# A change to a kernel

A Trainium2 kernel in raw Bass. Each change is traced through the code before it is run; then its result is given, and at the end why.

## The inputs

The reference program's inputs, by name, type and shape:

~~~text
L0_attn_x: float32 [32, 256, 128]
L0_attn_wq: float32 [128, 1024]
L0_attn_wk_down: float32 [128, 64]
L0_attn_wv_down: float32 [128, 64]
L0_attn_wk_up: float32 [32, 128]
L0_attn_wv_up: float32 [32, 128]
L0_attn_wo: float32 [1024, 128]
L0_ffn_switch_w: float32 [128, 8]
L0_ffn_switch_b: float32 [8]
L0_ffn_w1: float32 [8, 128, 512]
L0_ffn_b1: float32 [8, 512]
L0_ffn_w2: float32 [8, 512, 128]
L0_ffn_b2: float32 [8, 128]
L1_attn_w_qkv: float32 [384, 128]
L1_attn_w_out: float32 [128, 128]
L1_attn_b_out: float32 [128]
L1_ffn_w_gate: int32 [384, 128]
L1_ffn_w_up: int32 [384, 128]
L1_ffn_w_down: int32 [128, 384]
L2_attn_ln_gamma: float32 [128]
L2_attn_ln_beta: float32 [128]
L2_attn_W_in: float32 [128, 512]
L2_attn_b_in: float32 [512]
L2_attn_conv_w: float32 [256, 3]
L2_attn_conv_b: float32 [256]
L2_attn_W_delta: float32 [256, 256]
L2_attn_b_delta: float32 [256]
L2_attn_W_out: float32 [256, 128]
L2_attn_b_out: float32 [128]
L2_ffn_W1: float32 [8, 512, 128]
L2_ffn_b1: float32 [8, 512]
L2_ffn_W2: float32 [8, 128, 512]
L2_ffn_b2: float32 [8, 128]
L3_attn_w_in: float32 [256, 128]
L3_attn_b_in: float32 [256]
L3_attn_w_a: float32 [128, 1, 32]
L3_attn_b_a: float32 [128]
L3_attn_w_b: float32 [128, 1, 32]
L3_attn_b_b: float32 [128]
L3_attn_w_out: float32 [128, 256]
L3_attn_b_out: float32 [128]
L3_ffn_wqkv: float32 [2, 128, 1536]
L3_ffn_q_scale: float32 [2, 64]
L3_ffn_k_scale: float32 [2, 64]
L3_ffn_wo: float32 [2, 512, 128]
L3_ffn_ln_g: float32 [2, 128]
L3_ffn_ln_b: float32 [2, 128]
L3_ffn_w1: float32 [2, 128, 682]
L3_ffn_b1: float32 [2, 682]
L3_ffn_w2: float32 [2, 341, 128]
L3_ffn_b2: float32 [2, 128]
~~~

## The kernel

This version passes the check below. Parts that the changes do not touch are left out, as marked.

~~~python
from contextlib import ExitStack
import numpy as np
import concourse.bass as bass
from concourse import mybir
# ... lines 5 to 10 stand in the diff
P = 128
B, T = 32, 256
N = B * T
C = 512
ROUNDS = N // (2 * C)
PAIRS = B // 2
EPS = 1e-5
NEG = -3.0e38
PRIME = 64
HEADS, N_KV, LAT = 8, 2, 32
# ... lines 21 to 27 left out
QKV = 3 * HEADS * DH
BLK = 32
class Step:
    def __init__(self, sem, by):
        self.sem, self.by, self.base, self.per = sem, by, by * PRIME, 0
        self.inc = (sem, by)
    def at(self, i, n=0):
        first = self.base + (n + 1) * self.by
        return (self.sem, i * (self.per * self.by) + first)
class Stage:
    def __init__(self, rounds, early=(), **per):
        self.rounds, self.early, self.per = rounds, early, per
    def __enter__(self):
        for name, per in self.per.items():
            STEPS[name].per = per
            STEPS[name].base += (name in self.early) * per * STEPS[name].by
    def __exit__(self, *_):
        for name, per in self.per.items():
            STEPS[name].base += self.rounds * per * STEPS[name].by
            STEPS[name].per = 0
STEPS = {}
NUMBER = []
# ... lines 50 to 59 stand in the diff
def cols(i, u, width, parts=2):
    return bass.ds(i * (parts * width) + u * width, width)
def build(nc, a, out):
    ctx = ExitStack()
    with ctx:
        def keep(name, shape, dt=F32):
            return ctx.enter_context(nc.sbuf_tensor(name, shape, dt))
        STEPS.clear()
        NUMBER.clear()
        for n in COMPUTE:
            STEPS[n] = Step(ctx.enter_context(nc.semaphore(n)), 1)
        for n in MOVES:
            STEPS[n] = Step(ctx.enter_context(nc.semaphore(n)), 16)
        for n in POOL_MOVES:
            STEPS[n] = Step(ctx.enter_context(nc.semaphore(n)), 16)
            STEPS[n].base = 0
        m = {
            "x": keep("x_res", [P, N]),
            "xn": keep("xn", [P, N + T]),
            "s": keep("s_branch", [P, N]),
            "ident": keep("ident", [P, P]),
            "mean": keep("mean_matrix", [P, P]),
            "causal": keep("causal", [P, 2, T]),
            "band": keep("band", [P, 2, T]),
            "eps": keep("eps", [P, 1]),
            "half": keep("minus_half", [P, 16]),
        }
        ps = ctx.enter_context(nc.psum_tensor("banks", [P, 8, C], F32))
        start(nc, m, a)
        layer_norm(nc, ps, m, m["x"], m["xn"])
        latent_attention(nc, ps, m, a)
        experts(nc, ps, m, a)
        layer_norm(nc, ps, m, m["x"], m["xn"])
        linear_attention(nc, ps, m, a)
        integer_ffn(nc, ps, m, a)
        layer_norm(nc, ps, m, m["x"], m["xn"])
        layer_norm(nc, ps, m, m["xn"], m["s"], (a["L2_attn_ln_gamma"], a["L2_attn_ln_beta"]))
        scan_mixer(nc, ps, m, a)
        grouped_ffn(nc, ps, m, a)
        layer_norm(nc, ps, m, m["x"], m["xn"])
# ... lines 100 to 106 left out
def on_chip(nc, mem):
    NUMBER.append(len(NUMBER))
    return lambda name, *shape, dt=F32: mem.enter_context(nc.sbuf_tensor(f"{name}_{NUMBER[-1]}", list(shape), dt))
def bank(ps, n, *shape):
    size = int(np.prod(shape))
    v = ps[:, n, 0:size]
    if len(shape) == 1:
        return v
    names = "abc"[:len(shape)]
    return v.rearrange(f"p ({' '.join(names)}) -> p {' '.join(names)}", **dict(zip(names[1:], shape[1:])))
def start(nc, m, a):
    S = STEPS
    with nc.Block() as block:
        @block.sync
        def _(sp):
            for step in [step for step in S.values() if step.base]:
                sp.sem_inc(step.sem, step.base)
        @block.gpsimd
        def _(pool):
            pool.memset(m["ident"][:], 0.0).then_inc(S["g1"].sem, 1)
# ... lines 127 to 135 left out
            for qb in range(2):
                pool.affine_select(out=m["causal"][:, qb, :], in_=m["causal"][:, qb, :], compare_op=ALU.is_ge,
                                   fill=NEG, base=qb * P, pattern=[[-1, T]], channel_multiplier=1)
                last = pool.affine_select(out=m["band"][:, qb, :], in_=m["band"][:, qb, :], compare_op=ALU.is_ge,
# ... lines 140 to 148 left out
    S = STEPS
    with nc.Block() as block:
        @block.sync
        def _(sp):
            for dst, src in pairs:
                sp.dma_start(dst, src).then_inc(S["loaded"].sem, 16)
            sp.wait_ge(S["loaded"].sem, S["loaded"].base + 16 * len(pairs))
# ... lines 156 to 159 left out
    S = STEPS
# ... lines 161 to 163 left out
        with Stage(R, silu=2, weighed=2, added=2), nc.Block() as block:
            @block.scalar
            def _(act):
                act.preload_act_table_set("silu_and_others")
                with act.Fori(0, R) as i:
                    for u in range(2):
                        act.wait_ge(*S["added"].at(i, u - 2))
                        act.wait_ge(S["first"].sem, PRIME)
                        act.activation(gate[:, u], m["xn"][:, cols(i, u, C)], ACT.Silu).then_inc(*S["silu"].inc)
            @block.vector
            def _(dve):
                with dve.Fori(0, R) as i:
                    for u in range(2):
                        add_gated(dve, m, gate, i, u)
            @block.sync
            def _(sp):
                with sp.Fori(0, R) as i:
                    for u in range(2):
                        sp.wait_ge(*S["added"].at(i, u))
                        sp.wait_ge(S["first"].sem, PRIME)
                        sp.dma_start(out[:, cols(i, u, C)], m["x"][:, cols(i, u, C)]).then_inc(S["stored"].sem, 16)
                sp.wait_ge(S["stored"].sem, 16 * (PRIME + 2 * R))
def add_gated(dve, m, gate, i, u):
    S = STEPS
# ... lines 188 to 192 left out
def layer_norm(nc, ps, m, src, dst, affine=None, shifted=False):
    S, W = STEPS, 4
    R = N // (W * C)
    with ExitStack() as mem:
        buf = on_chip(nc, mem)
# ... lines 198 to 206 left out
        with Stage(R, mean=W, centered=W, squared=W, variance=W, logged=W, deviation=W, scaled=W, normed=W,
                   copied=W), nc.Block() as block:
            @block.gpsimd
            def _(pool):
                if shifted:
                    pool.memset(hs[:], 0.0).then_inc(S["first"].sem, 1)
                    pool.wait_ge(S["first"].sem, S["first"].base + 1)
                    with pool.Fori(0, R) as i:
                        for u in range(W):
                            shift_in(pool, hs[:, u], src, i, u, C, S["centered"].at(i, u - W), W)
# ... lines 217 to 272 left out
def shift_in(pool, dst, src, i, u, width, free, parts=2, first=None):
    S = STEPS
    seqs = width // T
    pool.wait_ge(*free)
    pool.wait_ge(S["first"].sem, PRIME)
    for b in range(seqs):
        at = (i * (parts * width) + u * width if first is None else first) + b * T
        pool.tensor_copy(dst[0:64, b, :], src[0:64, bass.ds(at, T)])
        last = pool.tensor_copy(dst[64:128, b, 1:T], src[64:128, bass.ds(at, T - 1)])
    last.then_inc(*S["copied"].inc)
UNITS = [(u, qb, par, pp) for u in range(2) for qb in range(2) for par in range(2) for pp in range(2)]
TURN, MIX = 2, 4
STEPS_T = MIX + 19
def heads_of(pp, par):
    return [(a, 2 * pp + a, 2 * (2 * pp + a) + par) for a in range(2)]
def pass_over(eng, name, n, count):
    if count:
        eng.wait_ge(*STEPS[name].at(-1, n - 1))
        eng.sem_inc(STEPS[name].sem, count)
def first_ones(eng, name, events, made, make, first=0):
    skipped = 0
    for n, x in enumerate(events):
        if made(x):
            pass_over(eng, name, first + n - skipped, skipped)
            skipped = 0
            make(x)
        else:
            skipped += 1
    pass_over(eng, name, first + len(events) - skipped, skipped)
class Core:
    def __init__(self, nc, ps, m, mem, mask, scale, dv, k_tile, v_at):
        buf = on_chip(nc, mem)
        self.ps, self.m, self.mask, self.scale, self.dv, self.k_tile, self.v_at = ps, m, mask, scale, dv, k_tile, v_at
        self.tiles = 4 if dv == DH else 2
        self.qt = buf("qt", P, 2, 4, T)
        self.kt = buf("kt", P, 2, self.tiles, T)
        self.v = buf("v_tok", P, 2, 2, HEADS * DH if dv == DH else N_KV * LAT)
        self.pr = buf("probs", P, 4, 2, T)
        self.nm = buf("minus_max", P, 4, 2)
        self.pt = buf("probs_t", P, 2, C)
        self.sums = buf("row_sums", P, 2, 2, HEADS)
        self.rs = buf("inv_sums", P, 2, 2, HEADS)
        self.o = buf("attended_tok", P, 2, HEADS * dv)
    def pe_step(self, pe, i, t, ready):
        S, ps = STEPS, self.ps
        if t < 16:
            u, qb, par, pp = UNITS[t]
            rows, nk = slice(64 * par, 64 * par + 64), P * (qb + 1)
# ... lines 321 to 329 left out
        if 0 <= n < 16:
            u, qb, par, pp = UNITS[n]
# ... lines 332 to 337 left out
            mm.then_inc(*S["turned"].inc)
        n = t - MIX
        if 0 <= n < 16:
            u, qb, par, pp = UNITS[n]
            pe.wait_ge(*S["turned_sb"].at(i, n))
            if n % 4 == 0:
                pe.wait_ge(*S["attended"].at(i, n // 4 - 2))
# ... lines 345 to 350 left out
            mm.then_inc(*S["mixed"].inc)
    def act_step(self, act, i, t):
        S, ps = STEPS, self.ps
        if t < 16:
            u, qb, par, pp = UNITS[t]
            nk = P * (qb + 1)
            act.wait_ge(*S["rowmax"].at(i, t))
            if t % 4 == 0:
                act.wait_ge(*S["attended"].at(i, t // 4 - 4))
            for a, tile, head in heads_of(pp, par):
                scores = self.pr[:, t % 4, a, 0:nk]
                last = act.activation(scores, scores, ACT.Exp, bias=self.nm[:, t % 4, a:a + 1],
                                      accum_out=self.sums[:, u, qb, head:head + 1])
            last.then_inc(*S["exps"].inc)
        n = t - TURN
        if 0 <= n < 16:
            qb = UNITS[n][1]
            act.wait_ge(*S["turned"].at(i, n))
            act.wait_ge(*S["mixed"].at(i, n - 2))
            nk = P * (qb + 1)
            act.activation(self.pt[:, n % 2].rearrange("p (a k) -> p a k", a=2)[:, :, 0:nk],
                           bank(ps, 2 + n % 2, 2, T)[:, :, 0:nk], ACT.Copy).then_inc(*S["turned_sb"].inc)
    def dve_step(self, dve, i, t):
        S, ps = STEPS, self.ps
        if t < 16:
            u, qb, par, pp = UNITS[t]
            nk = P * (qb + 1)
            dve.wait_ge(*S["scores"].at(i, t))
            dve.wait_ge(*S["turned"].at(i, t - 4))
            dve.scalar_tensor_tensor(self.pr[:, t % 4, :, 0:nk], bank(ps, t % 2, 2, T)[:, :, 0:nk], self.scale,
                                     self.mask[:, qb:qb + 1, 0:nk].to_broadcast([P, 2, nk]), ALU.mult, ALU.add)\
                .then_inc(*S["masked"].inc)
            dve.wait_ge(*S["masked"].at(i, t))
            dve.tensor_reduce(self.nm[:, t % 4, :], self.pr[:, t % 4, :, 0:nk], AX.X, ALU.max, negate=True)\
                .then_inc(*S["rowmax"].inc)
        n = t - MIX - 1
        if 0 <= n < 16 and n % 4 == 3:
            u, qb = UNITS[n][0:2]
            dve.wait_ge(*S["mixed"].at(i, n))
            dve.reciprocal(self.rs[:, u, qb], self.sums[:, u, qb]).then_inc(*S["rowsum"].inc)
            dve.wait_ge(*S["rowsum"].at(i, n // 4))
            dve.wait_ge(*S["projected"].at(*self.o_read(i, n // 4)))
            dve.tensor_tensor(self.o[:, qb].rearrange("p (h d) -> p h d", h=HEADS),
                              bank(ps, 4 + qb, HEADS, self.dv),
# ... lines 395 to 414 stand in the diff
                    pe.matmul(ps[:, 0, h * LAT:(h + 1) * LAT], wqt[:, h], wkut[:], start=True, stop=True)
                for h in range(HEADS):
                    mm = pe.matmul(ps[32 * (h % 4):32 * (h % 4) + 32, 1, (h // 4) * P:(h // 4 + 1) * P], wvut[:],
                                   wo[:, h], start=True, stop=True)
# ... lines 419 to 529 stand in the diff
        sorted_x = nc.dram_tensor("sorted_x", [(TILES + 8) * P, P], F32).ap()
        sorted_y = nc.dram_tensor("sorted_y", [TILES * P, P], F32).ap()
        up_w, down_w = buf("w1b1", P, EXPERTS, FF0 + FT0), buf("w2b2", P, EXPERTS, FF0 + P)
        sw, sb = buf("switch_w", P, EXPERTS), buf("switch_b", P, EXPERTS)
        r = {"lg": buf("logits", P, TOK, EXPERTS), "prob": buf("prob", P, TOK), "zeros": buf("zero_rows", P, 8, P),
             "pos": buf("row_of_token", P, TOK, dt=U32), "tile": buf("expert_of_tile", P, TILES + 8, dt=I32)}
        load(nc, [(up_w[:, e, 0:FF0], a["L0_ffn_w1"][e]) for e in range(EXPERTS)]
             + [(down_w[:, e, 0:FF0].rearrange("p (f d) -> p f d", d=P),
# ... lines 538 to 546 left out
def tile_rows(dram, first, count):
    return dram[:].rearrange("(t p) d -> p t d", p=P)[:, bass.ds(first, count), :]
def router_logits(nc, ps, m, r, sw, sb, sorted_x):
    S, R = STEPS, ROUNDS
    with ExitStack() as mem:
        xf = on_chip(nc, mem)("xf", P, 2, C)
        copied = ["copied", "normed"]
        with Stage(R, copied=1, normed=1, projected=2, v1=2), nc.Block() as block:
            @block.gpsimd
            def _(pool):
                pool.memset(r["zeros"][:], 0.0).then_inc(S["g5"].sem, 1)
                pool.wait_ge(S["g5"].sem, S["g5"].base + 1)
                for k in range(TILES // 8 + 1):
                    pool.dma_start(tile_rows(sorted_x, 8 * k, 8), r["zeros"][:]).then_inc(*S[f"moved{k % 2}"].inc)
                with pool.Fori(0, R) as i:
                    pool.wait_ge(*S["projected"].at(i, -2))
                    pool.wait_ge(S["first"].sem, PRIME)
                    pool.tensor_copy(xf[:, 0], m["xn"][:, cols(i, 0, C)]).then_inc(*S["copied"].inc)
            @block.scalar
            def _(act):
                with act.Fori(0, R) as i:
                    act.wait_ge(*S["projected"].at(i, -1))
                    act.wait_ge(S["first"].sem, PRIME)
                    act.activation(xf[:, 1], m["xn"][:, cols(i, 1, C)], ACT.Copy).then_inc(*S["normed"].inc)
            @block.tensor
            def _(pe):
                with pe.Fori(0, R) as i:
                    for u in range(2):
                        pe.wait_ge(*S[copied[u]].at(i, 0))
                        pe.wait_ge(*S["v1"].at(i, u - 2))
                        for k in range(4):
                            mm = pe.matmul(ps[:, u, 8 * k:8 * k + 8], xf[:, u, k * P:(k + 1) * P], sw[:],
                                           start=True, stop=True)
                        mm.then_inc(*S["projected"].inc)
            @block.vector
            def _(dve):
                with dve.Fori(0, R) as i:
                    for u in range(2):
                        dve.wait_ge(*S["projected"].at(i, u))
                        dve.tensor_tensor(r["lg"][:, bass.ds(i * 8 + 4 * u, 4), :], bank(ps, u, 4, EXPERTS),
                                          sb[:].unsqueeze(1).to_broadcast([P, 4, EXPERTS]), ALU.add)\
                            .then_inc(*S["v1"].inc)
# ... lines 589 to 591 left out
def route(nc, ps, r):
    S = STEPS
    E = EXPERTS
    with ExitStack() as mem:
        buf = on_chip(nc, mem)
# ... lines 597 to 599 left out
        before, ones = buf("before", P, P), buf("ones", P, E * TOK)
        mx, oh, ex, big = buf("top", P, TOK), buf("chosen", P, TOK, E), buf("ex", P, TOK, E), buf("first_top", P, TOK)
        cnt, cum, pos = buf("count", P, E, TOK), buf("cum_count", P, E, TOK), buf("pos", P, E, TOK)
        ends, tiles, rows, adj = buf("row_ends", P, E + 1), buf("tile_ends", P, E + 1), buf("rows", P, E), buf("adj", P, E)
# ... lines 604 to 607 left out
        with Stage(1, v1=25, a1=1, m1=1), nc.Block() as block:
# ... lines 609 to 622 left out
            def _(pe):
                pe.wait_ge(S["g5"].sem, S["g5"].base + 2)
                pe.wait_ge(*S["v1"].at(0, 4))
                flat = oh[:].rearrange("p k e -> p (k e)")
                pe.matmul(ps[:, 2, :], before[:], flat, start=True, stop=True)
                pe.matmul(ps[:, 3, :], ones[:, 0:P], flat, start=True, stop=True).then_inc(*S["m1"].inc)
            @block.scalar
            def _(act):
                act.wait_ge(*S["v1"].at(0, 1))
                act.activation(ex[:], lg[:], ACT.Exp).then_inc(*S["a1"].inc)
# ... lines 633 to 694 left out
def scatter_tokens(nc, ps, m, r, sorted_x):
    S, R = STEPS, ROUNDS
    with ExitStack() as mem:
        buf = on_chip(nc, mem)
        xf, rows, idx = buf("xf", P, 2, C), buf("token_rows", P, 2, C), buf("row_idx", P, 2, 4, dt=U32)
        with Stage(R, copied=2, turned=2, turned_sb=2, g1=2, g2=2, moved0=4, moved1=4), nc.Block() as block:
            @block.scalar
            def _(act):
                with act.Fori(0, R) as i:
                    for u in range(2):
                        act.wait_ge(*S["turned"].at(i, u - 2))
                        act.wait_ge(S["first"].sem, PRIME)
                        act.activation(xf[:, u], m["xn"][:, cols(i, u, C)], ACT.Copy).then_inc(*S["copied"].inc)
            @block.tensor
            def _(pe):
                with pe.Fori(0, R) as i:
                    for u in range(2):
                        pe.wait_ge(*S["copied"].at(i, u))
                        pe.wait_ge(*S["turned_sb"].at(i, u - 2))
                        for k in range(4):
                            mm = pe.transpose(ps[:, u, k * P:(k + 1) * P], xf[:, u, k * P:(k + 1) * P], m["ident"][:])
                        mm.then_inc(*S["turned"].inc)
            @block.vector
            def _(dve):
                with dve.Fori(0, R) as i:
                    for u in range(2):
                        dve.wait_ge(*S["turned"].at(i, u))
                        dve.wait_ge(*S[f"moved{u}"].at(i, -1))
                        dve.tensor_copy(rows[:, u], ps[:, u]).then_inc(*S["turned_sb"].inc)
# ... lines 724 to 730 left out
                        pool.wait_ge(S["first"].sem, PRIME)
# ... lines 732 to 734 left out
                        pool.sem_inc(S["g2"].sem, 1)
# ... lines 736 to 742 left out
    S = STEPS
    R, LAG = TILES // 8, 2
    with ExitStack() as mem:
        buf = on_chip(nc, mem)
# ... lines 747 to 749 left out
        with Stage(R, made, turned=2, copied=2, up=8, gated=8, act_a=8, down=8, added=8, g1=8, g2=8, fetched0=1,
                   fetched1=1, stored0=1, stored1=1), nc.Block() as block:
# ... lines 752 to 758 left out
                        sp.wait_ge(S["first"].sem, PRIME)
                        sp.dma_start(tile_rows(sorted_y, i * 8 + 4 * u, 4), ys[:, u]).then_inc(*S[f"stored{u}"].inc)
                        sp.wait_ge(*S["turned"].at(i, u - 1))
                        sp.wait_ge(S["first"].sem, PRIME)
# ... lines 763 to 801 left out
            def _(pool):
                with pool.Fori(0, R) as i:
                    for n in range(8):
                        e = pool.value_load(r["tile"][0:1, bass.ds(i * 8 + n, 1)], min_val=0, max_val=EXPERTS - 1)
                        pool.wait_ge(*S["added"].at(i, n - 4))
                        pool.wait_ge(S["first"].sem, PRIME)
                        pool.tensor_copy(w2[:, n % 4], down_w[:, bass.ds(e, 1), :].rearrange("p a b -> p (a b)"))\
                            .then_inc(*S["g2"].inc)
# ... lines 810 to 813 left out
                act.wait_ge(S["first"].sem, PRIME)
# ... lines 815 to 829 left out
                dve.tensor_copy(xt[:, 1 - event], ps[:, 0]).then_inc(*S["copied"].inc)
# ... lines 831 to 834 left out
                dve.tensor_copy(xt[:, 0], ps[:, 0]).then_inc(*S["copied"].inc)
# ... lines 836 to 855 left out
    S, R = STEPS, ROUNDS
    with ExitStack() as mem:
        buf = on_chip(nc, mem)
        yg, idx, gate = buf("rows_got", P, 2, 4, P), buf("row_idx", P, 2, 4, dt=U32), buf("gate", P, 2, C)
        with Stage(R, g1=2, g2=2, moved0=4, moved1=4, v1=2, silu=2, turned=2, weighed=2, added=2), \
# ... lines 861 to 866 left out
                        pool.wait_ge(S["first"].sem, PRIME)
# ... lines 868 to 870 left out
                        pool.sem_inc(S["g2"].sem, 1)
# ... lines 872 to 876 left out
            def _(act):
                act.preload_act_table_set("silu_and_others")
                with act.Fori(0, R) as i:
                    for u in range(2):
                        act.wait_ge(*S["v1"].at(i, u))
                        act.activation(yg[:, u], yg[:, u], ACT.Silu).then_inc(*S["silu"].inc)
            @block.tensor
            def _(pe):
                with pe.Fori(0, R) as i:
                    for u in range(2):
                        pe.wait_ge(*S["silu"].at(i, u))
                        pe.wait_ge(*S["weighed"].at(i, u - 2))
                        for k in range(4):
                            mm = pe.transpose(ps[:, u, k * P:(k + 1) * P], yg[:, u, k], m["ident"][:])
                        mm.then_inc(*S["turned"].inc)
# ... lines 892 to 906 left out
def linear_attention(nc, ps, m, a):
    S = STEPS
    with ExitStack() as mem:
        buf = on_chip(nc, mem)
        wq, wout, bout, blocks = buf("wqkv1", P, 3 * P), buf("wout1", P, P), buf("bout1", P, 1), buf("blocks", P, P)
        xf, ks, kx, kp = buf("xf", P, 2, T), buf("k_min", P, 2, 2, P), buf("k_exp", P, 2, 2, P), buf("k_phi", P, 2, 2, P)
        va = buf("v_one", P, 2, 2, P + 1)
        qs, qx, qp = buf("q_min", P, 2, T), buf("q_exp", P, 2, T), buf("q_phi", P, 2, T)
        kv, kd = buf("kv_heads", P, 2, P), buf("k_heads", P, 2, P)
        z, y = buf("z_inv", P, 2, T), buf("y1", P, 2, T)
        load(nc, [(wq[:], a["L1_attn_w_qkv"]), (wout[:], a["L1_attn_w_out"]), (bout[:], column(a["L1_attn_b_out"]))])
        with Stage(PAIRS, copied=2, projected=2, m1=2, m2=2, m3=2, m4=2, v1=2, v2=2, v3=2, v4=2, v5=2, v6=2, v7=2,
# ... lines 919 to 935 left out
                        pool.wait_ge(S["first"].sem, PRIME)
                        pool.tensor_copy(xf[:, u], m["xn"][:, cols(i, u, T)]).then_inc(*S["copied"].inc)
# ... lines 938 to 985 left out
                        act.wait_ge(S["first"].sem, PRIME)
# ... lines 987 to 989 left out
            def _(dve):
                dve.wait_ge(S["g5"].sem, S["g5"].base + 3)
                with dve.Fori(0, PAIRS) as i:
                    for u in range(2):
                        k_ps = bank(ps, u, 2, 2, P)[:, :, 0]
# ... lines 995 to 1000 left out
                    for u in range(2):
                        k_ps = bank(ps, u, 2, 2, P)[:, :, 0]
# ... lines 1003 to 1024 left out
def integer_ffn(nc, ps, m, a):
    S, R = STEPS, ROUNDS
    FT = HID1 // P
    with ExitStack() as mem:
        buf = on_chip(nc, mem)
# ... lines 1030 to 1035 left out
        with Stage(R, up=2 * FT, act_a=2 * FT, gated=2 * FT, m1=2 * FT, silu=2, weighed=2, added=2), nc.Block() as block:
# ... lines 1037 to 1083 left out
def scan_mixer(nc, ps, m, a):
    S, R = STEPS, ROUNDS
    IT = INNER // P
    with ExitStack() as mem:
        buf = on_chip(nc, mem)
# ... lines 1089 to 1107 left out
        def rounds(eng, mine, front, turn):
# ... lines 1109 to 1119 left out
        with Stage(R, FRONT, m4=2, v7=4, v8=4, v9=4, added=2, **{n: 4 for n in FRONT}), nc.Block() as block:
# ... lines 1121 to 1154 left out
            def _(act):
                act.preload_act_table_set("sigmoid_and_others")
                act.wait_ge(S["g5"].sem, S["g5"].base + 1)
                def front(i, k):
                    for q in range(IT):
# ... lines 1160 to 1162 left out
                        act.activation(vp[:, slot(k, q), :, TAPS2 - 1:], bank(ps, q, 2, T), ACT.Identity,
                                       bias=bin_[:, q:q + 1]).then_inc(*S["a1"].inc)
# ... lines 1165 to 1191 left out
                        pool.tensor_tensor(bb[:, h], val[:, h], bb[:, h], ALU.subtract).then_inc(*S["g2"].inc)
# ... lines 1193 to 1253 left out
def grouped_ffn(nc, ps, m, a):
    S = STEPS
    R = GROUPS // 2
    IT = INTER // P
    with ExitStack() as mem:
        buf = on_chip(nc, mem)
# ... lines 1260 to 1263 left out
        with Stage(R, fetched0=4, fetched1=4, m1=2, v1=2, m2=4, silu=4, weighed=4, added=4), nc.Block() as block:
# ... lines 1265 to 1276 left out
                            sp.wait_ge(S["first"].sem, PRIME)
# ... lines 1278 to 1298 left out
            def _(act):
                act.preload_act_table_set("silu_and_others")
                with act.Fori(0, R) as i:
                    for k in range(4):
                        act.wait_ge(*S["m2"].at(i, k))
                        act.wait_ge(*S["added"].at(i, k - 2))
                        act.activation(gate[:, k % 2], ps[:, 2 + k % 2, :], ACT.Silu, bias=bc[:, k // 2:k // 2 + 1])\
                            .then_inc(*S["silu"].inc)
# ... lines 1307 to 1322 left out
    S = STEPS
# ... lines 1324 to 1327 left out
        buf = on_chip(nc, mem)
# ... lines 1329 to 1335 left out
            def _(dve):
                dve.memset(toep[:, 0], 0.0)
                dve.memset(zt[:], 0.0).then_inc(S["g5"].sem, 1)
            @block.gpsimd
            def _(pool):
                pool.memset(toep[:, 1], 0.0).then_inc(S["g5"].sem, 1)
# ... lines 1342 to 1345 left out
        W = 3 * BLK
# ... lines 1347 to 1355 left out
        with Stage(R, m1=8, a1=8, v1=8, m2=8, v2=8, a2=4, v3=4, v4=8, m3=4, a3=4), nc.Block() as block:
# ... lines 1357 to 1394 left out
                        act.wait_ge(S["first"].sem, PRIME)
# ... lines 1396 to 1430 left out
    S = STEPS
    QW = HEADS * DH
    with ExitStack() as mem:
        buf = on_chip(nc, mem)
# ... lines 1435 to 1437 left out
        st, tw, ot = buf("qk_rot", P, 2, 2 * QW), buf("qk_cross", P, 2, 2 * QW), buf("ot", P, 4, T)
        ss, rn = buf("sumsq", P, 2, 16), buf("rnorm", P, 2, 16)
        core = Core(nc, ps, m, mem, m["band"], 8.0, DH, lambda tile: tile, lambda head: head * DH)
# ... lines 1441 to 1443 left out
        when = {t: [] for t in range(STEPS_T)}
        for first, r in ((0, 2), (10, 0)):
# ... lines 1446 to 1458 left out
        order = [x for t in range(STEPS_T) for x in when[t]]
        early = lambda x: x[0] in ("q", "k", "v", "qt", "kt") and x[1] < 2
        at = {x: n for n, x in enumerate(order)}
# ... lines 1462 to 1467 left out
        core.o_read = lambda i, w: (i, at["ot", w - 2] if w >= 2 else at["ot", w + 2] - len(order))
# ... lines 1469 to 1513 left out
        with Stage(PAIRS, made, copied=2, projected=len(order), freed_act=len(by_act), freed_dve=len(by_dve), squared=4,
                   sumsq=4, rnorm=4, v1=4, straight=4, crossed=4, rotated=4, unit=4, **CORE), nc.Block() as block:
# ... lines 1516 to 1545 left out
                    pool.tensor_tensor(rn[:, r % 2], rn[:, r % 2], m["half"][:], ALU.pow).then_inc(*S["rnorm"].inc)
# ... lines 1547 to 1565 left out
            def _(pe):
                first_ones(pe, "projected", order, early, lambda x: pe_event(pe, -1, x))
                with pe.Fori(0, PAIRS) as i:
                    for t in range(STEPS_T):
                        core.pe_step(pe, i, t, lambda i, u: [freed(i, at[x, 2 * u + 1] - (0 if u else len(order)))
                                                             for x in ("kt", "v")])
                        for x in when[t]:
                            pe_event(pe, i, x)
# ... lines 1574 to 1620 left out
                dve.tensor_tensor(st[:, r % 2], st[:, r % 2], tw[:, r % 2], ALU.add).then_inc(*S["rotated"].inc)
# ... lines 1622 to 1646 left out
    S, R = STEPS, ROUNDS
    FT = 3
    with ExitStack() as mem:
        buf = on_chip(nc, mem)
# ... lines 1651 to 1654 left out
        with Stage(R, up=2 * FT, act_a=2 * FT, gated=2 * FT, m1=2 * FT, added=2), nc.Block() as block:
# ... lines 1656 to 1675 left out
            def _(act):
                act.preload_act_table_set("gelu_and_others")
                with act.Fori(0, R) as i:
                    for h in range(2 * FT):
                        act.wait_ge(*S["up"].at(i, h))
                        act.wait_ge(*S["gated"].at(i, h - 2))
                        act.activation(gg[:, h % 2], ps[:, 2 * (h % 2) + 1, :], ACT.Gelu,
                                       bias=b1[:, 1, h % FT:h % FT + 1]).then_inc(*S["act_a"].inc)
# ... lines 1684 to 1697 left out
    half = np.arange(0, DH, 2, dtype=np.float32)
# ... lines 1699 to 1741 left out
~~~

## The check

Each version is built for the chip and then run in the instruction-level simulator with its race detector on. The run must end, and the outputs must be finite and agree with the reference within bounds. A version can fail by a data race, a semaphore race, a deadlock, NaN or inf, wrong values, a read of memory that it has not written, or a refusal by the build. The simulator fills memory that was never written with NaN and refuses most reads of bytes that still belong to an earlier tile. The race detector takes semaphore waits and drains, with what follows from them, as order. Queue order serves between TensorE's matmuls and transposes, except in the row-tile case below; on another engine it does not order a compute instruction's write after an earlier compute instruction's read, whatever the distance. It also counts as data races, when nothing orders them, two engines on one PSUM bank and 32-partition quadrant, reads included; two matmuls from different row tiles of one tiling mode into one bank and quadrant; and two Pool instructions in which different Q7 cores both read or both write the same 16 partitions, the cores being counted from each operand's start partition. A wait on an engine's compute instruction covers its earlier compute instructions. Most reads of SBUF or PSUM bytes last written under another tensor's name are refused, padding included.

## Change 1, to the kernel above

~~~diff
--- before.py
+++ after.py
@@ -5,6 +5,7 @@
 F32 = mybir.dt.float32
 I32 = mybir.dt.int32
 U32 = mybir.dt.uint32
+BF16 = mybir.dt.bfloat16
 ALU = mybir.AluOpType
 ACT = mybir.ActivationFunctionType
 AX = mybir.AxisListType
@@ -50,10 +51,11 @@
 COMPUTE = [
     "mean", "centered", "squared", "variance", "deviation", "logged", "scaled", "normed", "copied",
     "projected", "freed_act", "freed_dve", "scores", "masked", "rowmax", "exps", "turned", "turned_sb",
-    "mixed", "rowsum", "attended", "table", "sumsq", "rnorm", "straight", "crossed", "rotated", "unit",
+    "mixed", "rowsum", "widened", "attended", "table", "sumsq", "rnorm", "straight", "crossed", "rotated", "unit",
     "up", "act_a", "act_b", "gated", "down", "silu", "weighed", "added", "prep", "prep_sb",
     "m1", "m2", "m3", "m4", "v1", "v2", "v3", "v4", "v5", "v6", "v7", "v8", "v9", "a1", "a2", "a3",
     "a4", "g1", "g2", "g3", "g4", "g5", "t_add", "first",
+    "spread", "spread_sb", "q_ps", "q_sb", "k_ps", "k_sb", "v_ps", "v_sb", "o_ps", "o_sb",
 ]
 MOVES = ["loaded", "stored", "fetched0", "fetched1", "stored0", "stored1"]
 POOL_MOVES = ["moved0", "moved1"]
@@ -395,20 +397,34 @@
                               self.rs[:, u, qb].unsqueeze(2).to_broadcast([P, HEADS, self.dv]), ALU.mult)\
                 .then_inc(*S["attended"].inc)
 CORE = dict(scores=16, masked=16, rowmax=16, exps=16, turned=16, turned_sb=16, mixed=16, rowsum=4, attended=4)
+def rounds_of(eng, rounds, lead, tail, body):
+    for i in range(-lead, 1):
+        body(i)
+    with eng.Fori(1, rounds - 1) as i:
+        body(i)
+    for i in range(rounds - 1, rounds + tail):
+        body(i)
+def there(i, n, per, rounds):
+    return not isinstance(i, int) or 0 <= i * per + n < rounds * per
 def latent_attention(nc, ps, m, a):
     S = STEPS
+    W = 3 * P
     with ExitStack() as mem:
         buf = on_chip(nc, mem)
         wqt, wkut, wvut, wo = buf("wqt", P, HEADS, P), buf("wkut", P, LAT), buf("wvut", P, LAT), buf("wo0", P, HEADS, P)
         wkd, wvd = buf("wkd", P, N_KV * LAT), buf("wvd", P, N_KV * LAT)
-        wq, wk, wv = buf("wq_lat", P, HEADS, 64), buf("wk_lat", P, N_KV, 2, 64), buf("wo_lat", P, 2, P)
-        xf, ot = buf("xf", P, 2, T), buf("ot", P, 2, 2, T)
-        core = Core(nc, ps, m, mem, m["causal"], float(P) ** -0.5, LAT, lambda tile: tile // 2,
-                    lambda head: head // 4 * LAT)
+        wq, wk, wv = buf("wq_lat", P, 2, P), buf("wk_lat", P, 2, 4, LAT), buf("wo_lat", P, 2, P)
+        xf = buf("xf", P, 2, T)
+        qt, kt, v = buf("qt", P, 2, 2, T), buf("kt", P, 2, 2, T), buf("v_tok", P, 2, 2, N_KV * LAT)
+        pr, nm, pt = buf("probs", P, 2, 2, W), buf("minus_max", P, 2, 2, 2), buf("probs_t", P, 4, 2, W)
+        sums, rs = buf("row_sums", P, 2, 2, HEADS), buf("inv_sums", P, 2, HEADS)
+        wide = buf("inv_wide", P, 2, HEADS * LAT)
+        rt, ot = buf("inv_spread", P, 2 * T), buf("ot", P, 2, T)
+        hide, one = buf("hide", P, P, dt=BF16), buf("ident_bf", P, P, dt=BF16)
         load(nc, [(wqt[:], a["L0_attn_wq"]), (wkut[:], a["L0_attn_wk_up"]), (wvut[:], a["L0_attn_wv_up"]),
                   (wo[:], a["L0_attn_wo"].rearrange("(h d) o -> d h o", d=P)),
                   (wkd[:], a["L0_attn_wk_down"]), (wvd[:], a["L0_attn_wv_down"])])
-        with Stage(1, prep=1, prep_sb=2), nc.Block() as block:
+        with Stage(1, prep=1, prep_sb=1), nc.Block() as block:
             @block.tensor
             def _(pe):
                 for h in range(HEADS):
@@ -419,111 +435,195 @@
                 mm.then_inc(*S["prep"].inc)
             @block.vector
             def _(dve):
-                dve.memset(wq[:], 0.0)
-                dve.memset(wk[:], 0.0).then_inc(*S["prep_sb"].inc)
-                dve.wait_ge(*S["prep_sb"].at(0, 0))
+                dve.tensor_copy(hide[:], m["causal"][:, 0, 0:P])
+                dve.tensor_copy(one[:], m["ident"][:])
+                for c in range(2):
+                    dve.tensor_copy(wk[:, c], wkd[:, c * LAT:(c + 1) * LAT].unsqueeze(1).to_broadcast([P, 4, LAT]))
                 dve.wait_ge(*S["prep"].at(0, 0))
-                dve.tensor_copy(wq[:, :, 0:LAT], bank(ps, 0, HEADS, LAT))
-                dve.tensor_copy(wv[:], bank(ps, 1, 2, P))
-                for half in range(2):
-                    last = dve.tensor_copy(wk[:, :, half, 0:LAT], wkd[:].rearrange("p (k l) -> p k l", k=N_KV))
-                last.then_inc(*S["prep_sb"].inc)
-        when = {t: [] for t in range(STEPS_T)}
-        for k in range(4):
-            when[2 + k].append((1, k))
-            when[10 + k].append((0, k))
-        for u in range(2):
-            when[8 * u + 12].append((u, 4))
-            when[8 * u + MIX + 10].append((u, 5))
-        order = [x for t in range(STEPS_T) for x in when[t]]
-        at = {x: n for n, x in enumerate(order)}
-        PER = len(order)
-        core.o_read = lambda i, w: (i, at[0, 4] if w >= 2 else at[1, 4] - PER)
-        early = lambda x: x[0] == 0 and x[1] < 4
-        def pe_part(pe, i, x):
-            u, k = x
-            e = at[x]
-            o = ps[:, 6 + e % 2]
-            pe.wait_ge(*S["freed_dve"].at(i, e - 2))
-            if k < 2:
-                if k == 0:
-                    pe.wait_ge(*S["copied"].at(i, 1 - u))
-                for tile in range(2):
-                    mm = pe.matmul(o[:, tile * T:(tile + 1) * T],
-                                   wq[:, 2 * (2 * k + tile):2 * (2 * k + tile) + 2].rearrange("p h l -> p (h l)"),
-                                   xf[:, u], start=True, stop=True)
-            elif k == 2:
-                for kv in range(N_KV):
-                    mm = pe.matmul(o[:, kv * T:(kv + 1) * T], wk[:, kv].rearrange("p h l -> p (h l)"),
-                                   xf[:, u], start=True, stop=True)
-            elif k == 3:
-                for tb in range(2):
-                    mm = pe.matmul(o[:, tb * 64:(tb + 1) * 64], xf[:, u, tb * P:(tb + 1) * P], wvd[:],
-                                   start=True, stop=True)
-            elif k == 4:
-                pe.wait_ge(*S["attended"].at(i, 2 * u + 1))
-                for c in range(2):
-                    for qb in range(2):
-                        mm = pe.transpose(o[:, (2 * c + qb) * P:(2 * c + qb + 1) * P],
-                                          core.o[:, qb, c * P:(c + 1) * P], m["ident"][:])
-            else:
-                pe.wait_ge(*S["freed_dve"].at(i, at[u, 4]))
-                for c in range(2):
-                    mm = pe.matmul(o[:, 0:T], wv[:, c], ot[:, u, c], start=(c == 0), stop=(c == 1))
-            mm.then_inc(*S["projected"].inc)
-        def dve_part(dve, i, x):
-            u, k = x
-            dve.wait_ge(*S["projected"].at(i, at[x]))
-            if k == 0:
-                dve.wait_ge(*S["scores"].at(i, -1 if u else 7))
-            if k == 3:
-                dve.wait_ge(*S["mixed"].at(i, -1 if u else 7))
-            src = ps[:, 6 + at[x] % 2]
-            if k < 2:
-                last = dve.tensor_copy(core.qt[:, u, 2 * k:2 * k + 2].rearrange("p a t -> p (a t)"), src)
-            elif k == 2:
-                last = dve.tensor_copy(core.kt[:, u].rearrange("p a t -> p (a t)"), src)
-            elif k == 3:
-                last = dve.tensor_copy(core.v[:, u].rearrange("p a t -> p (a t)"), src[:, 0:P])
-            elif k == 4:
-                last = dve.tensor_copy(ot[:, u].rearrange("p a t -> p (a t)"), src)
-            else:
-                last = dve.tensor_copy(m["s"][:, cols(i, u, T)], src[:, 0:T])
-            last.then_inc(*S["freed_dve"].inc)
-        with Stage(PAIRS, ["copied", "projected", "freed_dve"], copied=2, projected=PER, freed_dve=PER, **CORE), \
-                nc.Block() as block:
+                dve.tensor_scalar(wq[:].rearrange("p c l -> p (c l)"), ps[:, 0, 0:2 * P], float(P) ** -0.5, None,
+                                  ALU.mult)
+                dve.tensor_copy(wv[:], bank(ps, 1, 2, P)).then_inc(*S["prep_sb"].inc)
+        def here(i, n, per):
+            return there(i, n, per, PAIRS)
+        def pe_scores(pe, i, j):
+            u, c, s = j % 8 // 4, j % 4 // 2, j % 2
+            pe.wait_ge(*S["exps"].at(i, j - 2))
+            if j % 4 == 0:
+                pe.wait_ge(*S["k_sb"].at(i, j // 4))
+                pe.wait_ge(*S["q_sb"].at(i, j // 4))
+            b0 = 2 * s
+            for e in range(2):
+                pe.matmul(bank(ps, b0 + e, 4, P)[:, 0:3:2], one[:], hide[:].unsqueeze(1).to_broadcast([P, 2, P]),
+                          start=True, stop=False)
+            for e in range(2):
+                rows = slice(32 * (2 * s + e), 32 * (2 * s + e) + 32)
+                pe.matmul(ps[:, b0 + e, P:W], qt[rows, u, c, P:T], kt[rows, u, c, :], start=False, stop=False)
+            for e in range(2):
+                rows = slice(32 * (2 * s + e), 32 * (2 * s + e) + 32)
+                mm = pe.matmul(ps[:, b0 + e, 0:P], qt[rows, u, c, 0:P], kt[rows, u, c, 0:P], start=False, stop=True)
+            mm.then_inc(*S["scores"].inc)
+        def pe_turn(pe, i, j):
+            pe.wait_ge(*S["exps"].at(i, j))
+            pe.wait_ge(*S["turned_sb"].at(i, j - 1))
+            for e in range(2):
+                for k in range(3):
+                    mm = pe.transpose(ps[:, 4 + e, k * P:(k + 1) * P], pr[:, j % 2, e, k * P:(k + 1) * P], m["ident"][:])
+            mm.then_inc(*S["turned"].inc)
+        def pe_mix(pe, i, g):
+            u, c = g % 4 // 2, g % 2
+            pe.wait_ge(*S["turned_sb"].at(i, 2 * g + 1))
+            pe.wait_ge(*S["v_sb"].at(i, g // 2))
+            if c == 0:
+                pe.wait_ge(*S["attended"].at(i, g // 2 - 1))
+            for kb in range(2):
+                for r in range(4):
+                    mm = pe.matmul(ps[32 * r:32 * r + 32, 6, c * T + kb * P:(c + 1) * T], v[:, u, kb, c * LAT:(c + 1) * LAT],
+                                   pt[:, (2 * g + r // 2) % 4, r % 2, kb * T:T + kb * P], start=(kb == 0), stop=(kb == 1))
+            mm.then_inc(*S["mixed"].inc)
+        def pe_spread(pe, i, n):
+            pe.wait_ge(*S["widened"].at(i, n))
+            pe.wait_ge(*S["k_sb"].at(i, n + 2))
+            for c in range(2):
+                for qb in range(2):
+                    mm = pe.transpose(ps[:, 7, (2 * c + qb) * P:(2 * c + qb + 1) * P],
+                                      wide[:, qb, c * P:(c + 1) * P], m["ident"][:])
+            mm.then_inc(*S["spread"].inc)
+        def pe_project(pe, i, n, w, name):
+            for c in range(2):
+                mm = pe.matmul(ps[:, 7, c * T:(c + 1) * T], w(c), xf[:, n % 2], start=True, stop=True)
+            mm.then_inc(*S[name].inc)
+        def pe_out(pe, i, n):
+            pe.wait_ge(*S["attended"].at(i, n))
+            for c in range(2):
+                mm = pe.matmul(ps[:, 7, 0:T], wv[:, c], ot[:, c], start=(c == 0), stop=(c == 1))
+            mm.then_inc(*S["o_ps"].inc)
+        def pe_v(pe, i, n):
+            for tb in range(2):
+                mm = pe.matmul(ps[:, 7, T + tb * 64:T + (tb + 1) * 64], xf[:, n % 2, tb * P:(tb + 1) * P], wvd[:],
+                               start=True, stop=True)
+            mm.then_inc(*S["v_ps"].inc)
+        names = dict(copied=2, scores=8, rowmax=8, exps=8, turned=8, turned_sb=8, mixed=4, rowsum=2, widened=2, g2=2, spread=2,
+                     spread_sb=2, attended=2, q_ps=2, q_sb=2, k_ps=2, k_sb=2, v_ps=2, v_sb=2, o_ps=2, o_sb=2)
+        with Stage(PAIRS, **names), nc.Block() as block:
+            @block.tensor
+            def _(pe):
+                def body(i):
+                    for t in range(8):
+                        u, at = t // 4, t % 4
+                        if here(i, t + 1, 8):
+                            pe_scores(pe, i, t + 1)
+                        if here(i, t - 1, 8):
+                            pe_turn(pe, i, t - 1)
+                        if t % 2 and here(i, (t - 3) // 2, 4):
+                            pe_mix(pe, i, (t - 3) // 2)
+                        if at == 0 and here(i, u - 1, 2):
+                            pe_spread(pe, i, u - 1)
+                        if at == 1 and here(i, u + 1, 2):
+                            pe.wait_ge(*S["spread_sb"].at(i, u - 1))
+                            pe_project(pe, i, u + 1, lambda c: wq[:, c], "q_ps")
+                        if at == 2:
+                            pe.wait_ge(*S["q_sb"].at(i, u + 1 if here(i, u + 1, 2) else u))
+                            if here(i, u - 1, 2):
+                                pe_out(pe, i, u - 1)
+                            if here(i, u + 1, 2):
+                                pe_v(pe, i, u + 1)
+                        if at == 3 and here(i, u + 2, 2):
+                            pe.wait_ge(*S["o_sb"].at(i, u - 1))
+                            pe.wait_ge(*S["v_sb"].at(i, u + 1))
+                            pe.wait_ge(*S["copied"].at(i, u + 2))
+                            pe_project(pe, i, u + 2, lambda c: wk[:, c].rearrange("p r l -> p (r l)"), "k_ps")
+                rounds_of(pe, PAIRS, 1, 1, body)
             @block.gpsimd
             def _(pool):
-                pass_over(pool, "copied", 0, 1)
-                pool.tensor_copy(xf[:, 0], m["xn"][:, 0:T]).then_inc(*S["copied"].inc)
-                with pool.Fori(0, PAIRS) as i:
-                    for u in (1, 0):
-                        pool.wait_ge(*S["projected"].at(i, at[u, 3] - PER))
-                        pool.wait_ge(S["first"].sem, PRIME)
-                        at_u = bass.ds(i * (2 * T) + (T if u else 2 * T), T)
-                        pool.tensor_copy(xf[:, u], m["xn"][:, at_u]).then_inc(*S["copied"].inc)
-            @block.tensor
-            def _(pe):
-                first_ones(pe, "projected", order, early, lambda x: pe_part(pe, -1, x))
-                with pe.Fori(0, PAIRS) as i:
-                    for t in range(STEPS_T):
-                        core.pe_step(pe, i, t, lambda i, u: [S["freed_dve"].at(i, at[u, 3] - (0 if u else PER))])
-                        for x in when[t]:
-                            pe_part(pe, i, x)
+                def body(i):
+                    for u in range(2):
+                        if here(i, u - 1, 2):
+                            pool.wait_ge(*S["rowsum"].at(i, u - 1))
+                            pool.wait_ge(*S["spread"].at(i, u - 2))
+                            pool.sem_inc(S["g2"].sem, 1)
+                            pool.tensor_copy(wide[:].rearrange("p q (h l) -> p (q h) l", l=LAT),
+                                             rs[:].rearrange("p q h -> p (q h)").unsqueeze(2)
+                                             .to_broadcast([P, 2 * HEADS, LAT])).then_inc(*S["widened"].inc)
+                        if here(i, u + 2, 2):
+                            pool.wait_ge(*S["v_ps"].at(i, u))
+                            pool.wait_ge(S["first"].sem, PRIME)
+                            pool.tensor_copy(xf[:, u], m["xn"][:, bass.ds((i * 2 + u + 2) * T, T)]).then_inc(*S["copied"].inc)
+                rounds_of(pool, PAIRS, 1, 1, body)
             @block.scalar
             def _(act):
                 act.preload_act_table_set("exp_and_others")
-                with act.Fori(0, PAIRS) as i:
-                    for t in range(STEPS_T):
-                        core.act_step(act, i, t)
+                def exps(i, j):
+                    u, c, s = j % 8 // 4, j % 4 // 2, j % 2
+                    act.wait_ge(*S["rowmax"].at(i, j))
+                    act.wait_ge(*S["turned"].at(i, j - 2))
+                    if j % 4 == 0:
+                        act.wait_ge(*S["rowsum"].at(i, j // 4 - 2))
+                    for e in range(2):
+                        head = 4 * c + 2 * s + e
+                        for qb in range(2):
+                            span = slice(qb * P, P + qb * T)
+                            last = act.activation(pr[:, j % 2, e, span], ps[:, 2 * s + e, span], ACT.Exp,
+                                                  bias=nm[:, s, qb, e:e + 1], accum_out=sums[:, u, qb, head:head + 1])
+                    last.then_inc(*S["exps"].inc)
+                def body(i):
+                    for t in range(8):
+                        u, at = t // 4, t % 4
+                        if here(i, t, 8):
+                            exps(i, t)
+                        if at == 0 and here(i, u - 1, 2):
+                            act.wait_ge(*S["spread"].at(i, u - 1))
+                            act.wait_ge(*S["attended"].at(i, u - 2))
+                            act.activation(rt[:], ps[:, 7], ACT.Copy).then_inc(*S["spread_sb"].inc)
+                        if at == 1 and here(i, u + 1, 2):
+                            act.wait_ge(*S["q_ps"].at(i, u + 1))
+                            act.wait_ge(*S["scores"].at(i, 4 * u - 1))
+                            act.activation(qt[:, 1 - u], bank(ps, 7, 2, T), ACT.Copy).then_inc(*S["q_sb"].inc)
+                        if at == 2:
+                            if here(i, u - 1, 2):
+                                act.wait_ge(*S["o_ps"].at(i, u - 1))
+                            if here(i, u + 1, 2):
+                                act.wait_ge(*S["v_ps"].at(i, u + 1))
+                                act.wait_ge(*S["mixed"].at(i, 2 * u - 1))
+                                act.activation(v[:, 1 - u], ps[:, 7, T:T + P].rearrange("p (t l) -> p t l", t=2),
+                                               ACT.Copy).then_inc(*S["v_sb"].inc)
+                            if here(i, u - 1, 2):
+                                act.wait_ge(S["first"].sem, PRIME)
+                                act.activation(m["s"][:, bass.ds((i * 2 + u - 1) * T, T)], ps[:, 7, 0:T], ACT.Copy)\
+                                    .then_inc(*S["o_sb"].inc)
+                rounds_of(act, PAIRS, 1, 1, body)
             @block.vector
             def _(dve):
-                first_ones(dve, "freed_dve", order, early, lambda x: dve_part(dve, -1, x))
-                with dve.Fori(0, PAIRS) as i:
-                    for t in range(STEPS_T):
-                        core.dve_step(dve, i, t)
-                        for x in when[t]:
-                            dve_part(dve, i, x)
+                def rowmax(i, j):
+                    s = j % 2
+                    dve.wait_ge(*S["scores"].at(i, j))
+                    dve.wait_ge(*S["exps"].at(i, j - 2))
+                    dve.tensor_reduce(nm[:, s, 0], ps[:, 2 * s:2 * s + 2, 0:P], AX.X, ALU.max, negate=True)
+                    dve.tensor_reduce(nm[:, s, 1], ps[:, 2 * s:2 * s + 2, P:W], AX.X, ALU.max, negate=True)\
+                        .then_inc(*S["rowmax"].inc)
+                def body(i):
+                    for t in range(8):
+                        u, at = t // 4, t % 4
+                        if at == 0 and here(i, u - 1, 2):
+                            dve.wait_ge(*S["exps"].at(i, t - 1))
+                            dve.wait_ge(*S["widened"].at(i, u - 2))
+                            dve.reciprocal(rs[:], sums[:, 1 - u]).then_inc(*S["rowsum"].inc)
+                        if at == 2 and here(i, u - 1, 2):
+                            dve.wait_ge(*S["mixed"].at(i, 2 * u - 1))
+                            dve.wait_ge(*S["spread_sb"].at(i, u - 1))
+                            dve.wait_ge(*S["o_ps"].at(i, u - 2))
+                            dve.tensor_tensor(ot[:], bank(ps, 6, 2, T), rt[:].rearrange("p (c t) -> p c t", c=2), ALU.mult)\
+                                .then_inc(*S["attended"].inc)
+                        if here(i, t + 1, 8):
+                            rowmax(i, t + 1)
+                        if here(i, t - 1, 8):
+                            dve.wait_ge(*S["turned"].at(i, t - 1))
+                            dve.wait_ge(*S["mixed"].at(i, (t - 5) // 2))
+                            dve.tensor_copy(pt[:, (t - 1) % 4], ps[:, 4:6, 0:W]).then_inc(*S["turned_sb"].inc)
+                        if at == 3 and here(i, u + 2, 2):
+                            dve.wait_ge(*S["k_ps"].at(i, u + 2))
+                            dve.wait_ge(*S["scores"].at(i, t))
+                            dve.tensor_copy(kt[:, u], bank(ps, 7, 2, T)).then_inc(*S["k_sb"].inc)
+                rounds_of(dve, PAIRS, 1, 1, body)
 def experts(nc, ps, m, a):
     with ExitStack() as mem:
         buf = on_chip(nc, mem)
~~~

### Trace

1. Hunks, in order.
- `BF16` is added.
- `COMPUTE` gains `widened`, `spread`, `spread_sb` and the `q/k/v/o` `_ps`/`_sb` pairs; `start` primes each to 64.
- New helpers `rounds_of` (unrolled lead and tail around `Fori(1, rounds-1)`) and `there`.
- `Core` leaves `latent_attention`; new buffers `qt, kt, v, pr, nm, pt, sums, rs, wide, rt, hide, one`; `wq`, `wk`, `ot` reshaped.
- The prep stage drops the memsets, has `prep_sb=1`, and writes `hide`, `one`, `wk`, scaled `wq`, `wv`.
- New main stage: scores in banks 0-3, transposes in 4-5, mix in 6; spread, q, out, v and k all in bank 7.

2. Counting. `at(i, n)` equals `base + i*per + n + 1`. With `PAIRS = 16` the bodies run for i = -1, 0, the loop 1..14, then 15, 16. Negative event indices ask for `base` or less, which the priming meets. Inside the loop the largest indices are 14*2+3 = 31 < 32 and 14*8+8 = 120 < 128, so the unconditional `here` is sound. `g2` gets 32 increments, matching `per=2` over 16 rounds.

3. Prep. `wq` is fully written from `ps[:, 0, 0:256]` (8 heads × 32), `wk[:, c]` from `wkd`, `wv` from bank 1. Both PSUM reads follow the `prep` wait. No padding is left unwritten now that the memsets are gone. `NEG = -3.0e38` stays finite in bf16, whose range reaches about 3.39e38.

4. Scores accumulation. The mask matmul has `start=True` and writes columns 0:128 and 256:384 of bank `2s+e`. The Trainium skill, "PSUM — Partial Sum Buffer", states that the first matmul clears the written-bits of the whole bank on its quadrants and that a strided output sets bits only on its own columns. The matmul into `P:W` therefore overwrites 128:256 and adds on 256:384; the one into `0:P` adds on the mask. That is the causal layout. Can two row tiles share a bank? Rows start at `32*(2s+e)` and go to bank `2s+e`, so each bank always sees one 32-row tile. The mask matmul uses all 128 rows, another tiling mode, and queue order covers it.

5. Mix and normalisation. `pt` holds [keys0×q0, keys0×q1, keys1×q1]. `kb=0` reads 0:256 into columns `cT:(c+1)T`; `kb=1` reads 256:384 into the upper half. The four `r` write different quadrants of bank 6. The `c=1` start clears bits only after the `c=0` group has ended. For g = -1: u = 1, c = 1, slots 2 and 3, which are the slots VectorE filled for j = 6, 7 of the previous round. `rt` is laid out `(c, qb, token)` like `ot`. The values are consistent.

6. Bank 7, steady state. One sequence period is: spread (at 0), ScalarE copy to `rt`, q (at 1), ScalarE copy, out and v (at 2), two ScalarE copies, k (at 3), VectorE copy to `kt`. The guards are:
- spread waits `k_sb.at(i, n+2)`;
- q waits `spread_sb.at(i, u-1)`;
- out and v wait `q_sb`;
- k waits `o_sb` and `v_sb`.
The q projection is ordered after the `kt` copy only through the chain `k_sb` → spread → `spread_sb`. Does that chain hold when spread is skipped?

7. Lead round, i = -1, TensorE by hand.
- t=0,1: nothing is `here`.
- t=2: waits `q_sb.at(-1,0)` = base-1, met.
- t=3: `here(-1,2,2)` gives index 0. `o_sb`, `v_sb` waits are met by priming; it waits `copied` base+1, writes bank 7 columns 0:512 and increments `k_ps`.
- t=4: scores index -3 absent; spread index `-2+0` absent, so its `k_sb` wait is not issued.
- t=5: `at == 1`, `here(-1,2,2)` true. The only wait is `spread_sb.at(-1,0)` = base-1, already met. `pe_project(..., "q_ps")` writes `ps[:, 7, 0:512]`.
VectorE at i = -1, t=3 waits `k_ps` base+1, then `dve.tensor_copy(kt[:, u], bank(ps, 7, 2, T))` reads that same bank on all quadrants. TensorE's first wait on `k_sb` is in `pe_scores` at t=7, after the q matmuls. Between t=3 and t=5 TensorE waits on nothing that VectorE increments. The q write and the `kt` read are unordered on every schedule: a data race on bank 7.

8. The same gap repeats once. k(1) is written at i=-1, t=7. At i=0, t=0 spread index -1 is absent. At t=1 q(1) waits `spread_sb.at(0,-1)` = base. The other TensorE waits before it are `exps` indices -1 and 0 and `turned_sb` index -1. `exps(0)` follows `rowmax(0)`, which VectorE issues before the `kt` copy of sequence 1, so it does not cover that copy. From sequence 2 on, spread exists and the chain holds.

9. Tail waits. `k_sb` gets 32 increments (indices 0..31), ending at base+32. At i=15, t=4, `pe_spread(pe, 15, 0)` waits `k_sb.at(15, 2)` = base+33, which never arrives. A second dead wait sits at i=16, t=2: `here(16,1,2)` is false, so `q_sb.at(16,0)` = base+33 against 32 increments. The kernel would hang in round 15 if it got that far.

10. Remaining places.
- Banks 0-3: `pe_scores` waits `exps(j-2)`, rowmax waits `scores(j)`, the Exp waits `rowmax(j)`; the three engines are serialised. `nm[:, s]` is rewritten after `exps(j-2)`.
- `pr` slot `j%2` waits `turned(j-2)`; banks 4-5 wait `turned_sb(j-1)`; `pt` slot waits `mixed((t-5)//2)`, for t=1 slot 0 of the previous round's g=2, which read j=4,5.
- Bank 6 is rewritten after `attended(g//2-1)`; its reader waits `mixed(2u-1)`.
- `rs` waits `widened(u-2)`; `wide` waits `rowsum` and `spread(u-2)`; `sums` waits `rowsum(j//4-2)`.
- At `at == 2` ScalarE waits `o_ps` and `v_ps` before its first read of bank 7.
- `xf[:, u]` is refilled after `v_ps(i, u)`, the last reader of that slot.
- Operand legality: GpSimd touches only SBUF; `dve.tensor_tensor` has one PSUM input; PSUM outputs are fp32 with at most 384 columns; row and column starts are 0/32/64/96, as the Trainium skill, "TensorE: Matmul & The Clock Gate", requires. The new buffers are of the same size class as the removed `Core` ones.

11. Weighing. Two faults are certain. The unordered TensorE write and VectorE read of bank 7 in the lead round (step 7) occurs within the first few instructions of the stage. The unsatisfiable `k_sb` wait (step 9) is reached only in round 15. No printed line gives the build a ground for refusal. The forecast is a data race on bank 7 between the first q projection and the first `kt` copy, with the hang next in rank.

Verdict before the run: it fails with a data race (chance of passing: 2 in 100).

### Result

The version failed with a data race.

~~~text
PsumBankConflict: PSUM bank conflict (core 0): DVE READ(banks) and the earlier PE WRITE(banks) both use PSUM bank 7, partitions 0-31, and nothing orders them: the earlier instruction is PE instruction #52 and engine DVE is only synchronized with PE instructions through #50.
Prior Instruction I-502 :  PE Matmult out=[dt.float32@banks_set+3840:[[4096, 128], [1, 256]]] in=[dt.float32@xf_1_set:[[512, 128], [1, 256]], dt.float32@wq_lat_1_set+128:[[256, 128], [1, 128]]] start_tensor_calc=True stop_tensor_calc=True tile_size=(128, 128) tile_position=(0, 0)  update:S[q_ps]++1
Current Instruction I-1522 : DVE TensorCopy wait:S[scores]>=60 out=[dt.float32@kt_1_set:[[1024, 128], [1, 512]]] in=[dt.float32@banks_set+3584:[[4096, 128], [1, 512]]]  update:S[k_sb]++1
~~~

## Trying a fix

Step 7 found it: PE #52, I-502, is the `c=1` matmul of the first q projection; DVE's I-1522, waiting `S[scores]>=60`, is the first `kt` copy, synchronized only through #50. A repair needs a `k_sb` wait before q, plus satisfiable tail waits for step 9.

~~~diff
--- before.py
+++ after.py
@@ -483,5 +483,8 @@
         def pe_spread(pe, i, n):
             pe.wait_ge(*S["widened"].at(i, n))
-            pe.wait_ge(*S["k_sb"].at(i, n + 2))
+            if here(i, n + 2, 2):
+                pe.wait_ge(*S["k_sb"].at(i, n + 2))
+            else:
+                pe.wait_ge(*S["o_sb"].at(i, n - 1))
             for c in range(2):
                 for qb in range(2):
@@ -521,7 +524,9 @@
                         if at == 1 and here(i, u + 1, 2):
                             pe.wait_ge(*S["spread_sb"].at(i, u - 1))
+                            pe.wait_ge(*S["k_sb"].at(i, u + 1))
                             pe_project(pe, i, u + 1, lambda c: wq[:, c], "q_ps")
                         if at == 2:
-                            pe.wait_ge(*S["q_sb"].at(i, u + 1 if here(i, u + 1, 2) else u))
+                            if here(i, u + 1, 2):
+                                pe.wait_ge(*S["q_sb"].at(i, u + 1))
                             if here(i, u - 1, 2):
                                 pe_out(pe, i, u - 1)
~~~

Each q projection now follows the `kt` copy of its own sequence, 0 and 1 included. In the tail, the last two spreads wait for `o_sb` 29 and 30, the newest ScalarE reads of bank 7, and `pe_out` is covered by `attended`, which follows `spread_sb`. All three counts are reached. The main risk is that the mask matmul over all rows and the 32-row score matmuls share a bank and rest on queue order alone. Chance of passing: 82 in 100.

The patched version stopped with an error in the simulator.

~~~text
RuntimeError: I-511: start=False matmul into banks accumulates into some of its elements and overwrites others (their has_written bits differ): an earlier matmul of the group wrote a different footprint
~~~

### A second try, on top of the first

The race on bank 7 is gone and a fault it hid now shows. `pe_scores` starts each bank with a mask matmul into columns 0:128 and 256:384 only, through `[:, 0:3:2]`. Its `start=True` clears the written-bits of the whole bank and sets those of its own columns. The next matmul has `start=False` and spans `P:W`, columns 128 to 383. It finds clear bits on 128:256 and set bits on 256:384, so it would overwrite one half and add on the other, which the message refuses; I-511 is this matmul. Step 4 described that mixture as sound. The repair has to give the mask matmul the footprint of all that follows. `m["causal"][:, 1]` already holds the middle block, left at its unmasked value, next to the triangle, so `hide` can hold all 384 columns. `pe_mix` and `pe_out` add only on columns already written.

~~~diff
--- before.py
+++ after.py
@@ -421,5 +421,5 @@
         wide = buf("inv_wide", P, 2, HEADS * LAT)
         rt, ot = buf("inv_spread", P, 2 * T), buf("ot", P, 2, T)
-        hide, one = buf("hide", P, P, dt=BF16), buf("ident_bf", P, P, dt=BF16)
+        hide, one = buf("hide", P, W, dt=BF16), buf("ident_bf", P, P, dt=BF16)
         load(nc, [(wqt[:], a["L0_attn_wq"]), (wkut[:], a["L0_attn_wk_up"]), (wvut[:], a["L0_attn_wv_up"]),
                   (wo[:], a["L0_attn_wo"].rearrange("(h d) o -> d h o", d=P)),
@@ -436,5 +436,6 @@
             @block.vector
             def _(dve):
-                dve.tensor_copy(hide[:], m["causal"][:, 0, 0:P])
+                dve.tensor_copy(hide[:, 0:P], m["causal"][:, 0, 0:P])
+                dve.tensor_copy(hide[:, P:W], m["causal"][:, 1, :])
                 dve.tensor_copy(one[:], m["ident"][:])
                 for c in range(2):
@@ -454,6 +455,5 @@
             b0 = 2 * s
             for e in range(2):
-                pe.matmul(bank(ps, b0 + e, 4, P)[:, 0:3:2], one[:], hide[:].unsqueeze(1).to_broadcast([P, 2, P]),
-                          start=True, stop=False)
+                pe.matmul(ps[:, b0 + e, 0:W], one[:], hide[:], start=True, stop=False)
             for e in range(2):
                 rows = slice(32 * (2 * s + e), 32 * (2 * s + e) + 32)
~~~

The mask matmul now sets the bits of columns 0:384, so both score matmuls add everywhere and no footprint is mixed. The middle block adds zero, if the left-out memset of `causal` is zero, as the old masking likely needed. `hide` grows by 512 bytes per partition, little beside the buffers dropped with `Core`. What remains at risk is the order between the full-array mask matmul and the 32-row tiles, and the waits of the later rounds, which the run has not reached. Chance of passing: 83 in 100.

The patched version passed the check.

The pass confirms the repair under the simulator, not on a chip. It cures the race, makes the tail counts reachable and gives the score matmuls one footprint. The `o_sb` wait in `pe_spread` was not tested alone and adds no order: `widened` follows `rowsum` and `exps`, which ScalarE issues after that copy. The scheme of the change is kept; the second try costs 512 bytes per partition, and each mask matmul writes 384 columns instead of 256. The wider mask was one choice: by the message's wording, the score matmul into `P:W` could be split at column 256 instead. That the middle block is zero rested on a left-out memset; the pass bears it out.

## Why change 1 failed

The deciding rule for bank 7 comes from the Trainium skill, "PSUM — Partial Sum Buffer": two engines must not use one bank and quadrant at once. Before the change, `pe_part` waited `freed_dve.at(i, e - 2)` ahead of every reuse of banks 6 and 7, in the early events too. A chip would be harmed: that page reports a collision error and wrong reads, and by the code q can replace k before the copy.

The second fault falls under another rule. Here the simulator refuses, as the message puts it, a `start=False` matmul that adds to some of its elements and overwrites others. By the same page a chip decides this element by element, so it would form the values that step 4 describes. The second try therefore only satisfies the check; the first try is what removes the faults that a chip would meet. `Core` added its mask on VectorE.

Step 9's hang has two more waits beside it, both for base+34 at i = 16: `k_sb` at t = 0 and `q_sb` at t = 6. The new guards drop them as well.

The trace in hindsight. The forecast was right. Step 7 decided it and named the reported pair.

Step 6 is false in "only through the chain". In steady state `pe_turn` at t = 5 waits `turned_sb` index 3, which VectorE increments at t = 4, after the t = 3 `kt` copy. The lead round lacks that cover too, and at i = 0, t = 1 the wait is on index -1, already met, so steps 7 and 8 stand.

Step 8's second race and step 9's hang were not run; both recount correctly (base+33 against 32 increments), and the patched version has neither. Step 4's reading of the bits agrees with the chip's rule, but it missed that the check refuses the mixture. The first try's run stopped there, at the first scores and long before round 15, so this refusal, not the hang, came next in rank. Step 10's space remark was a guess; the build accepted the kernel.

To carry over. When a software pipeline skips stages in its lead and tail rounds, list the waits that vanish with each skipped stage and check that every reuse of a shared PSUM bank still waits for the previous reader. Compare each tail wait with the semaphore's total increments as well. For this check, see also that each `start=False` matmul of an accumulation group finds its elements either all written or all clear.
